# A change to a kernel

A Trainium2 kernel in raw Bass. Each change is traced through the code before it is run; then its result is given, and at the end why.

## The inputs

From the reference program:

~~~python
kernel_name = 'mk_seq_preln_d4_jaxref_r8_2510c3'
~~~

The reference program's inputs, by name, type and shape:

~~~text
L0_attn_hidden_states: float32 [8, 512, 128]
L0_attn_Wq: float32 [128, 128]
L0_attn_Wk: float32 [128, 128]
L0_attn_Wv: float32 [128, 128]
L0_attn_Wo: float32 [128, 128]
L0_ffn_Wv: float32 [128, 128]
L0_ffn_bv: float32 [128]
L0_ffn_Wg: float32 [8, 128]
L0_ffn_bg: float32 [8]
L0_ffn_Wp: float32 [8, 8, 128]
L0_ffn_alpha: float32 []
L0_ffn_g_r: float32 [8]
L0_ffn_b_r: float32 [8]
L0_ffn_g_c: float32 [8]
L0_ffn_b_c: float32 [8]
L0_ffn_W1: float32 [8, 32, 128]
L0_ffn_b1: float32 [8, 32]
L0_ffn_W2: float32 [8, 128, 32]
L0_ffn_b2: float32 [8, 128]
L1_attn_Wq: float32 [128, 128]
L1_attn_Wk: float32 [128, 128]
L1_attn_Wv: float32 [128, 128]
L1_attn_Wo: float32 [128, 128]
L1_attn_bo: float32 [128]
L1_attn_Wf: float32 [8, 64]
L1_attn_bf: float32 [64]
L1_ffn_router_w: float32 [16, 128]
L1_ffn_gate_up_proj: float32 [16, 128, 256]
L1_ffn_down_proj: float32 [16, 128, 128]
L1_ffn_shared_gate_w: float32 [512, 128]
L1_ffn_shared_up_w: float32 [512, 128]
L1_ffn_shared_down_w: float32 [128, 512]
L2_attn_WQ: float32 [128, 128]
L2_attn_WK: float32 [128, 128]
L2_attn_WV: float32 [128, 128]
L2_ffn_expert_sel: float32 [32, 128]
L2_ffn_keys: float32 [32, 128, 64]
L2_ffn_values: float32 [32, 64, 128]
L3_attn_norm1_w: float32 [128]
L3_attn_norm2_w: float32 [128]
L3_attn_dw_kernel: float32 [128, 1, 4]
L3_attn_dw_bias: float32 [128]
L3_attn_pw_w: float32 [128, 128]
L3_attn_pw_b: float32 [128]
L3_attn_x_proj_w: float32 [104, 8]
L3_attn_dt_proj_w: float32 [8, 8]
L3_attn_dt_proj_b: float32 [8]
L3_attn_A_log: float32 [16, 48]
L3_attn_out_proj_w: float32 [128, 128]
L3_attn_out_proj_b: float32 [128]
L3_attn_gate_w: float32 [256, 128]
L3_attn_up_w: float32 [256, 128]
L3_attn_down_w: float32 [128, 256]
L3_ffn_W_fc: float32 [512, 128]
L3_ffn_W_proj: float32 [128, 512]
~~~

## The kernel

This version passes the check below. Parts that the changes do not touch are left out, as marked.

~~~python
import numpy as np
import concourse.bass as bass
from concourse import mybir
from contextlib import ExitStack
NL = 8
D, T, NT = 128, 512, 4
BIGNEG = -1.7014118346046923e38
class Op:
    def __init__(self, eng, fn, waits, cost):
        self.eng, self.fn, self.waits, self.cost = eng, fn, waits, cost
        self.used, self.n, self.sem, self.end = False, 0, None, None
class Queues:
    NAMES = ("tensor", "vector", "scalar", "gpsimd", "sync")
    AFTER = dict(tensor=158, vector=92, scalar=116, gpsimd=26, sync=60)
    BEFORE = dict(tensor=72, vector=37, scalar=37, gpsimd=63, sync=70)
    def __init__(self):
        self.q = {e: [] for e in self.NAMES}
        self.free = {e: 0.0 for e in self.NAMES}
        self.into = None
    def put(self, eng, fn, *waits, sem=None, cost=100.0):
        flat = []
        for w in waits:
            flat += [w] if isinstance(w, Op) else [x for x in (w or []) if x is not None]
        for w in flat:
            w.used = True
        op = Op(eng, fn, flat, cost)
        op.sem = sem
        if self.into is None:
            self.place(op)
        else:
            self.into[eng].append(op)
        return op
    def start(self, op):
        t = self.free[op.eng]
        for w in op.waits:
            if w.end is None:
                return None
            t = max(t, w.end + self.BEFORE[op.eng])
        return t
    def place(self, op):
        t = self.start(op)
        self.free[op.eng] = t + (50.0 if op.sem is not None else op.cost)
        op.end = t + op.cost + self.AFTER[op.eng]
        self.q[op.eng].append(op)
    def merge(self, programs, ahead=120):
        held = [{e: [] for e in self.NAMES} for _ in programs]
        alive = [True] * len(programs)
        while True:
            for i, g in enumerate(programs):
                while alive[i] and sum(map(len, held[i].values())) < ahead:
                    self.into = held[i]
                    alive[i] = next(g, self) is not self
                    self.into = None
            best = None
            for i, h in enumerate(held):
                for e, ops in h.items():
                    if ops:
                        t = self.start(ops[0])
                        if t is not None and (best is None or t < best[0]):
                            best = (t, i, e)
            if best is None:
                break
            self.place(held[best[1]][best[2]].pop(0))
        assert not any(ops for h in held for ops in h.values())
    def number(self):
        for ops in self.q.values():
            n = 0
            for op in ops:
                if op.used and op.sem is None:
                    n += 1
                    op.n = n
# ... lines 72 to 89 left out
def program(nc, x_d, w_d, out_d, cols, groups):
    f32, bf16, f32r = mybir.dt.float32, mybir.dt.bfloat16, mybir.dt.float32r
    ALU, ACT, AX = mybir.AluOpType, mybir.ActivationFunctionType, mybir.AxisListType.X
    NB = x_d.shape[1] // T
    W = w_d.shape[1]
    Q = Queues()
    ctx = ExitStack()
    with ctx:
        def sb(name, shape, dt=f32):
            return ctx.enter_context(nc.sbuf_tensor(name, shape, dt))
        def sem(name):
            return ctx.enter_context(nc.semaphore(name))
        wt = sb("wt", [128, W])
        sems = {e: sem("s_" + e) for e in Q.q}
        def wv(name):
            a, b = cols[name]
            return wt[:, a:b]
        def width(ap):
            n = 1
            for z in ap.shape[1:]:
                n *= z
            return n
        def pe(fn, *w, cost):
            return Q.put("tensor", fn, *w, cost=cost)
        def dve(fn, *w, n=512):
            return Q.put("vector", fn, *w, cost=62 + 1.05 * n)
        def act(fn, *w, n=512, ptr=0):
            return Q.put("scalar", fn, *w, cost=52 + 0.833 * n + 93 * ptr)
        def pool(fn, *w, cost):
            return Q.put("gpsimd", fn, *w, cost=cost)
        def mm(out, l, r, start, stop, *w, loose=False):
            n = width(r)
            c = max(64, n) / 2.4
            if r.dtype == f32 or (r.dtype == f32r and n < 256):
                c *= 4
            if n < 64:
                c *= 1.3
            return pe(lambda e: e.matmul(out, l, r, start=start, stop=stop, skip_group_check=loose), *w, cost=c)
        def tr(out, i, *w):
            n = i.shape[0]
            return pe(lambda e: e.transpose(out, i, wv("ident")[0:n, 0:n]), *w, cost=n * 0.95)
        def tt(out, a, b, op, *w):
            return dve(lambda e: e.tensor_tensor(out, a, b, op), *w, n=width(out))
        def ptt(out, a, b, op, *w):
            n = width(out)
            return pool(lambda e: e.tensor_tensor(out, a, b, op), *w, cost=160 * n + 300 if op == POW else 170 + 2.06 * n)
        def ts(out, a, s1, op0, s2, op1, *w):
            n = width(out) // 2 + 58 * sum(not isinstance(z, (int, float, type(None))) for z in (s1, s2))
            if op1 is None:
                return dve(lambda e: e.tensor_scalar(out, a, s1, None, op0), *w, n=n)
            return dve(lambda e: e.tensor_scalar(out, a, s1, s2, op0, op1), *w, n=n)
        def cp(out, a, *w):
            return dve(lambda e: e.tensor_copy(out, a), *w, n=width(out))
        def stt(out, a, s, b, op0, op1, *w):
            return dve(lambda e: e.scalar_tensor_tensor(out, a, s, b, op0, op1), *w, n=width(out))
        def red(out, a, op, *w, neg=None):
            return dve(lambda e: e.tensor_reduce(out, a, AX, op, negate=neg), *w, n=width(a))
        def rcp(out, a, *w):
            return dve(lambda e: e.reciprocal(out, a), *w, n=8 * width(out))
        def ac(out, a, f, *w, **kw):
            ptr = sum(not isinstance(z, (int, float)) for z in kw.values())
            return act(lambda e: e.activation(out, a, f, **kw), *w, n=width(out), ptr=ptr)
        MUL, ADD, SUB, MAX, LT, POW = ALU.mult, ALU.add, ALU.subtract, ALU.max, ALU.is_lt, ALU.pow
        COPY, IDN, EXP, TANH, SQR, RELU, LN, ABS = (ACT.Copy, ACT.Identity, ACT.Exp, ACT.Tanh, ACT.Square,
                                                    ACT.Relu, ACT.Ln, ACT.Abs)
        xt = [sb(f"xt{i}", [128, T]) for i in range(4)]
        s_x = [sem(f"s_x{b}") for b in range(NB)]
        s_w = [sem(f"s_w{g}") for g in range(len(groups))]
        s_o = [sem(f"s_o{b}") for b in range(NB)]
        t_w, t_x = {}, {}
        def load_x(b, *w):
            dst = xt[b % 4]
            return Q.put("sync", lambda e: e.dma_start(dst[:, :], x_d[:, b * T:(b + 1) * T]), *w, sem=s_x[b], cost=2500)
        t_x[0] = load_x(0)
        for g, (a, b) in enumerate(groups):
            t_w[g] = Q.put("sync", lambda e, a=a, b=b: e.dma_start(wt[:, a:b], w_d[:, a:b]), t_w[g - 1] if g else None,
                           sem=s_w[g], cost=2000 + 2.9 * (b - a))
            if g == 0 and NB > 1:
                t_x[1] = load_x(1)
        for i in range(2, min(4, NB)):
            t_x[i] = load_x(i)
        identb = sb("identb", [128, 128], bf16)
        mqb = sb("mqb", [128, 128], bf16)
        half_b1 = sb("half_b1", [128, 2])
        wfs = sb("wfs", [128, 256], f32r)
        gb2 = sb("gb2", [128, 4])
        Wc = sb("Wc", [128, 4 * 128])
        cb = sb("cb", [128, 1])
        negA = sb("negA", [128, 6])
        sel8 = sb("sel8", [128, 256], bf16)
        sel32 = sb("sel32", [128, 2048], bf16)
        repr_ = sb("repr", [128, 1024], f32r)
        C = {}
        def bf3(dst1, dst2, dst3, src, r1, r2, *w):
            d = cp(dst1, src, *w)
            d = tt(r1, src, dst1, SUB, d)
            d = cp(dst2, r1, d)
            d = tt(r2, r1, dst2, SUB, d)
            return cp(dst3, r2, d)
        def consts(o):
            C["id"] = cp(identb[:, :], wv("ident"), t_w[0])
            C["mq"] = cp(mqb[:, :], wv("mneg"))
            C["b1"] = ts(half_b1[:, :], wv("b1"), 0.5, MUL, None, None, t_w[1])
            a0 = ac(gb2[:, 0:1], wv("alpha"), EXP, t_w[1], scale=-1.0)
            a1 = ts(gb2[:, 1:2], gb2[:, 0:1], 1.0, ADD, None, None, a0)
            a2 = rcp(gb2[:, 2:3], gb2[:, 1:2], a1)
            ts(wv("gc"), wv("gc"), gb2[:, 2:3], MUL, None, None, a2)
            C["gb"] = ts(wv("bc"), wv("bc"), gb2[:, 2:3], MUL, None, None, a2)
            def select(dst, n, i, *w):
                v = dst.rearrange("p (e f) -> p e f", f=i)
                b = lambda k: wv("ident")[:, k * n:k * n + n].unsqueeze(2).to_broadcast([128, n, i])
                d = tt(v, b(0), b(1), ADD, *w)
                return tt(v, v, b(2), ADD, d)
            C["sel8"] = select(sel8[:, :], 8, 32, t_w[0])
            yield
            lo, hi, raw = o.sm[:, 0:256], o.sm[:, 256:512], wv("a1f")
            d = cp(wfs[:, :], raw, t_w[2])
            d = tt(lo, raw, wfs[:, :].bitcast(f32), SUB, d)
            d = ts(hi, wfs[:, :].bitcast(f32), wv("hl")[:, 0:1], MUL, None, None, d)
            C["wfs"] = stt(wfs[:, :], lo, wv("hl")[:, 1:2], hi, MUL, ADD, d)
            yield
            C["sel32"] = select(sel32[:, :], 32, 64)
            yield
            for d_ in range(8):
                C["rep"] = cp(repr_[:, 128 * d_:128 * d_ + 128].rearrange("p (h j) -> p h j", j=8),
                              wv("ident").rearrange("p (h j) -> p h j", j=8)[:, :, d_:d_ + 1].to_broadcast([128, 16, 8]))
            for k in range(4):
                C["conv"] = ts(Wc[:, 128 * k:128 * k + 128], wv("pwT"), wv("dw")[:, k:k + 1], MUL, None, None, t_w[6])
            m = mm(o.P[3][:, 0:1], wv("pwT"), wv("dwb"), True, True, t_w[6], o.f[3])
            o.f[3] = C["cb"] = tt(cb[:, :], o.P[3][:, 0:1], wv("pwb"), ADD, m)
            c0 = ac(negA[:, :], wv("Alog"), EXP, t_w[6])
            C["A"] = ts(negA[:, :], negA[:, :], -1.0, MUL, None, None, c0)
            yield
        class S:
            pass
        NTILE = 19
        def stream(s):
            o = S()
            o.P = [ctx.enter_context(nc.psum_tensor(f"P{s}{i}", [128, 512], f32)) for i in range(4)]
            o.M = sb(f"M{s}", [128, NTILE * T])
            o.T = [o.M[:, i * T:(i + 1) * T] for i in range(NTILE)]
            o.up = sb(f"up{s}", [128, T + 3])
            o.sm = sb(f"sm{s}", [128, 560])
            o.st = sb(f"st{s}", [128, 40])
            o.i2 = dve(lambda e: e.memset(o.up[:, :], 0.0))
            o.t = None
            o.f = [None] * 4
            return o
        def tiles(o, a, b):
            return o.M[:, a * T:b * T]
        def bcol(ap):
            return ap.to_broadcast([128, 128])
        def v3(ap, a):
            return ap.rearrange("p (a b) -> p a b", a=a)
        def to_tokens(o, x, b, xtok, *w):
            for j in range(4):
                m = tr(o.P[b][:, 128 * j:128 * j + 128], x[:, 128 * j:128 * j + 128], *w, o.f[b])
            o.f[b] = a = ac(xtok[:, :], o.P[b][:, :], COPY, m)
            return a
        def to_features(o, xtok, b, dst, *w, scale=None):
            for j in range(4):
                m = tr(o.P[b][:, 128 * j:128 * j + 128], xtok[:, 128 * j:128 * j + 128], w[j if len(w) == 4 else 0], o.f[b])
# ... lines 252 to 256 left out
        XT = NTILE - 1
        def norm(o, x, t_in, dst):
            xk, st = o.T[XT], o.st
            a = to_tokens(o, x, 0, xk, t_in)
            b = [dve(lambda e, j=j: e.bn_stats(st[:, 6 * j:6 * j + 6], xk[:, 128 * j:128 * j + 128]), a, n=128)
                 for j in range(4)]
            for j in range(4):
                d = dve(lambda e, j=j: e.bn_aggr(st[:, 24 + 2 * j:26 + 2 * j], st[:, 6 * j:6 * j + 6]), b[j], n=8)
            d = ts(st[:, 32:36], st[:, 24:32].rearrange("p (j c) -> p j c", c=2)[:, :, 1], 1e-5, ADD, None, None, d)
            o.rs = p = ptt(st[:, 36:40], st[:, 32:36], wv("mhalf")[:, 0:4], POW, d)
            d = []
            for j in range(4):
                c = xk[:, 128 * j:128 * j + 128]
                d.append(ts(c, c, st[:, 24 + 2 * j:25 + 2 * j], SUB, st[:, 36 + j:37 + j], MUL, p))
            o.tt = d[3]
            o.t = to_features(o, xk, 1, dst, *d)
            yield
        def rms(o, xk, t_in, dst, gain, of_norm=False):
            st, y = o.st, o.T[XT - 1]
            if of_norm:
                d = tt(st[:, 0:4], st[:, 36:40], st[:, 36:40], MUL, o.rs)
                d = tt(st[:, 0:4], st[:, 0:4], st[:, 24:32].rearrange("p (j c) -> p j c", c=2)[:, :, 1], MUL, d)
                d = ts(st[:, 32:36], st[:, 0:4], 1e-6, ADD, None, None, d)
            else:
                for j in range(4):
                    c = xk[:, 128 * j:128 * j + 128]
                    d = dve(lambda e, j=j, c=c: e.tensor_tensor_reduce(
                        out=y[:, 128 * j:128 * j + 128], in0=c, in1=c, scale=1.0, scalar=0.0, op0=MUL, op1=ADD,
                        accum_out=st[:, 24 + j:25 + j]), t_in, n=150)
                d = ts(st[:, 32:36], st[:, 24:28], 1.0 / 128, MUL, 1e-6, ADD, d)
            p = ptt(st[:, 36:40], st[:, 32:36], wv("mhalf")[:, 0:4], POW, d)
            d = []
            for j in range(4):
                c = slice(128 * j, 128 * j + 128)
                d.append(ts(y[:, c], xk[:, c], st[:, 36 + j:37 + j], MUL, None, None, p, t_in))
            o.t = to_features(o, y, 1, dst, *d, scale=gain)
            yield
        def topk_left(o, vals, k, mx, rep, fill, t_in):
            for j in range(4):
                m = dve(lambda e, j=j: e.max(mx[:, j, :], vals[:, j, :]), t_in, n=40)
            m = dve(lambda e: e.memset(mx[:, :, k:8], -3.0e38), m, n=32)
            for j in range(4):
                r = dve(lambda e, j=j: e.match_replace(rep[:, j, :], mx[:, j, :], vals[:, j, :], fill), m, n=40)
            return m, r
        def heads_out(o, wo, oA, oB, oq, oT, low, t_last):
            P, f = o.P, o.f
            b2 = [oA, oB]
            for i in range(2):
# ... lines 305 to 309 left out
                if low is None:
                    d = rcp(rd, src[:, :, :, 8], m)
                else:
                    d = ts(rd, src[:, :, :, 8], low, MAX, None, None, m)
                    d = rcp(rd, rd, d)
                dst = oq[:, :].rearrange("p (w g h c) -> p w g h c", w=4, g=2, c=8)
                f[i] = to = tt(dst[:, :, i], src[:, :, :, 0:8], rd.unsqueeze(3).to_broadcast([128, 4, 8, 8]), MUL, d)
            t = to_features(o, oq, 2, oT[:, :], to)
            return mm(P[3][:, :], wo, oT[:, :], True, True, t, f[3])
        def attn0(o, x, t_in):
            P, f, Tt = o.P, o.f, o.T
            xn, q, oA, oB = Tt[0], Tt[1], Tt[XT], Tt[5]
            vam = tiles(o, 2, 5)[:, 0:1296]
            ks, kst, qst = o.R[0], o.R[1:3], o.R[3:5]
            PTg = [tiles(o, 6, 10), tiles(o, 10, 14)]
            pq = [Tt[14], Tt[15]]
            negm = o.sm[:, 64:128].rearrange("p (w h) -> p w h", w=4)
            tz = pool(lambda e: e.memset(vam, 0.0), t_in, cost=1500)
            blk = vam.rearrange("p (g h c) -> p g h c", g=2, c=81)
            tz = pool(lambda e: e.memset(blk[:, :, :, 8:9], 1.0), tz, cost=200)
            yield from norm(o, x, t_in, xn[:, :])
            for g in range(4):
                m = mm(P[1][0:96, 128 * g:128 * g + 128], wv("a0k")[:, 96 * g:96 * g + 96], xn[:, 0:128], True, True, o.t, f[1])
            a = ac(ks[0:96, :], P[1][0:96, :], COPY, m)
            f[1] = tks_ = tt(ks[64:96, :], P[1][64:96, :], ks.bitcast(f32)[64:96, :], SUB, a)
            m = mm(P[0][:, 0:128], xn[:, 0:128], wv("a0v"), True, True, f[0])
            f[0] = tv = cp(blk[:, :, :, 0:8], P[0][:, 0:128].rearrange("p (g h c) -> p g h c", g=2, c=8), m, tz)
            tqs, tks, used = [None] * 4, [None] * 4, [None] * 4
            def stacks(g, b):
                i = g % 2
                m = mm(P[b][0:96, :], wv("a0q")[:, 96 * g:96 * g + 96], xn[:, :], True, True, o.t, f[b])
                sc = float(8.0 ** -0.5)
                a = ac(qst[i][0:96, :], P[b][0:96, :], COPY, m, used[g - 2] if g > 1 else None, scale=sc)
                f[b] = tqs[g] = stt(qst[i][32:64, :], P[b][32:64, :], sc, qst[i].bitcast(f32)[32:64, :], MUL, SUB, a)
                args = (v3(kst[i][0:96, :], 4), ks.bitcast(f32)[0:96, 128 * g:128 * g + 128].unsqueeze(1).to_broadcast([96, 4, 128]),
                        wv("hms")[0:96, :].unsqueeze(2).to_broadcast([96, 4, 128]), MUL, tks_, used[g - 2] if g > 1 else None)
                tks[g] = ptt(*args) if g else tt(*args)
            stacks(0, 2)
            yield
            mq4 = mqb[:, :].unsqueeze(1).to_broadcast([128, 4, 128])
            pv = [None, None]
            units = [(g, w) for g in range(4) for w in range(4)]
            sb_ = [0, 1]
            te = {}
            last = [None, None]
            def score(n):
                g, w = units[n]
                b = n % 2
                used[g] = mm(P[b][:, :], qst[g % 2][0:96, 128 * w:128 * w + 128], kst[g % 2][0:96, :], True, False,
                             tqs[g], tks[g], f[b])
                m = mm(v3(P[b][:, :], 4), identb[:, :], mq4, False, True, C["id"], C["mq"])
                nm = negm[:, w, 4 * g:4 * g + 4]
                r = red(nm, v3(P[b][:, :], 4), MAX, m, neg=True)
                p = pq[n % 2]
                for h in range(4):
                    a = ac(p[:, 128 * h:128 * h + 128], P[b][:, 128 * h:128 * h + 128], EXP, r, te.get(n - 2),
                           bias=negm[:, w, 4 * g + h:4 * g + h + 1])
                f[b] = a
                return a
            nxt = score(0)
            yield
            for n, (g, w) in enumerate(units):
                cur = nxt
                if n < 15:
                    nxt = score(n + 1)
                yield
                p = pq[n % 2]
                PT = PTg[g % 2].rearrange("p (h w q) -> p h w q", h=4, w=4)
                tb = 3 if g < 2 else 2
                if w == 1 and g < 3:
                    stacks(g + 1, tb)
                for h in range(4):
                    m = tr(P[tb][:, 128 * h:128 * h + 128], p[:, 128 * h:128 * h + 128], cur, f[tb])
                te[n] = m
                if n % 2:
                    f[tb] = tp = cp(PT[:, :, w, :], v3(P[tb][:, :], 4), m, pv[g % 2])
                else:
                    f[tb] = tp = ac(PT[:, :, w, :], v3(P[tb][:, :], 4), COPY, m, pv[g % 2])
                tpp = (tp, tprev) if w else (tp,)
                tprev = tp
                yield
                if w == 3:
                    gg = g // 2
                    for h in range(4):
                        hh = 4 * (g % 2) + h
                        c = 648 * gg + 72 * hh
                        m = mm(P[2 + gg][0:72, :], vam[:, c:c + 72], PTg[g % 2][:, 512 * h:512 * h + 512],
                               hh == 0, hh == 7, *tpp, tv, f[2 + gg])
                    pv[g % 2] = last[gg] = m
                    if g == 1:
                        f[2] = a2 = ac(oA[0:72, :], P[2][0:72, :], COPY, m)
                    yield
            on = xn
            f[3] = a3 = ac(oB[0:72, :], P[3][0:72, :], COPY, last[1])
            for i, (z, a) in enumerate(((oA, a2), (oB, a3))):
                for w in range(4):
                    m = tr(P[i][:, 72 * w:72 * w + 72], z[0:72, 128 * w:128 * w + 128], a, f[i])
                src = P[i][:, 0:288].rearrange("p (w h c) -> p w h c", w=4, c=9)
                rd = o.sm[:, 32 * i:32 * i + 32].rearrange("p (w h) -> p w h", w=4)
                d = rcp(rd, src[:, :, :, 8], m)
                dst = on[:, :].rearrange("p (w g h c) -> p w g h c", w=4, g=2, c=8)
                f[i] = to = tt(dst[:, :, i], src[:, :, :, 0:8], rd.unsqueeze(3).to_broadcast([128, 4, 8, 8]), MUL, d)
            yield
            t = to_features(o, on, 2, q[:, :], to)
            m = mm(P[3][:, :], wv("a0o"), q[:, :], True, True, t, f[3])
            f[3] = o.t = tt(x, x, P[3][:, :], ADD, m)
            yield
        def silu_times(g, other, th, s, dst, t_g, t_oth, *fr):
            a = ac(th, g, TANH, t_g, *fr, scale=0.5)
            d = stt(s, th, 1.0, g, ADD, MUL, a)
            return d, stt(dst, s, 0.5, other, MUL, MUL, d, t_oth)
        def gates_to_rows(o, g, n, gp, r1, r2, b, dst, z, t_in):
            gv = gp.rearrange("p (j c) -> p j c", j=4)
            d = bf3(gv[:, :, 0:n], gv[:, :, n:2 * n], gv[:, :, 2 * n:3 * n], g, r1, r2, z, t_in)
            for j in range(4):
                m = mm(o.P[b][:, 128 * j:128 * j + 128], gv[:, j, :], identb[:, :], True, True, d, o.f[b])
            o.f[b] = a = ac(dst, o.P[b][:, :], COPY, m)
            return a
        def bfw(tile, i=0):
            return tile[:, 256 * i:256 * i + 256].bitcast(bf16)
        def ffn0(o, x, t_in):
            P, f, Tt, sm = o.P, o.f, o.T, o.sm
            xn, VT, rp, p2 = Tt[0], Tt[1], Tt[2], Tt[3]
# ... lines 433 to 441 left out
            def hidden(c):
                m = mm(P[3][:, :], wv("f0w1")[:, 128 * c:128 * c + 128], VT[:, :], True, True, f[3], tv)
                a0 = ac(hb[:, :], P[3][:, :], IDN, m, ts1[0], bias=wv("b1")[:, c:c + 1])
                f[3] = ta[c] = ac(th[:, :], P[3][:, :], TANH, a0, C["b1"], scale=0.5, bias=half_b1[:, c:c + 1])
            def swish(c):
                ts1[c] = stt(s1[c][:, :], th[:, :], 1.0, hb[:, :], ADD, MUL, ta[c])
# ... lines 448 to 511 left out
            yield
        def attn1(o, x, t_in):
            P, f, Tt = o.P, o.f, o.T
            xn, oA, oB = Tt[0], Tt[3], Tt[4]
# ... lines 516 to 529 left out
            def bank():
                nonlocal turn
                turn ^= 1
                return turn
            def stack(dst, w, g, *wait):
                b = bank()
                m = mm(P[b][0:96, :], wv(w)[:, 96 * g:96 * g + 96], xn[:, :], True, True, o.t, f[b])
                a = ac(dst[0:96, :], P[b][0:96, :], COPY, m, to, *wait)
                f[b] = d = tt(dst[32:64, :], P[b][32:64, :], dst.bitcast(f32)[32:64, :], SUB, a)
                return d
# ... lines 540 to 574 left out
            def qfeat(c):
                b, g = bank(), c // 2
                mq[g] = m = mm(P[b][:, :], wfs[0:98, 128 * (c % 2):128 * (c % 2) + 128], qst[g % 2][0:98, :], True, True,
                               tqs[g], to, f[b])
                f[b] = ta[c] = ac(qf[c % 2][:, :], P[b][:, :], RELU, m, used[c % 2])
# ... lines 580 to 595 left out
        def ffn1(o, x, t_in):
# ... lines 597 to 618 left out
            def routed():
                nonlocal txs, tmT
                txs = to_features(o, xk, 1, xs[:, :], d)
                for j in range(4):
                    m = mm(P[1][:, 128 * j:128 * j + 128], mp[:, 128 * j:128 * j + 128], identb[:, :], True, True, d2, f[1])
                f[1] = tmT = ac(mT, P[1][:, :], COPY, m)
            yield
            um = [None, None]
            tready = [None, None]
            def up(u):
                i = u % 2
                if u < 4:
# ... lines 631 to 655 left out
        def attn2(o, x, t_in):
# ... lines 657 to 668 left out
            f[1] = tk = ac(kT[:, :], P[1][:, :], COPY, m)
            ds_ = red(sm[:, 8:9], xn[:, :], ADD, tx)
            yield
            m = mm(P[2][:, 0:128], bcol(sm[:, 8:9]), wv("a2v"), True, True, ds_, f[2])
            f[2] = tvs = ac(Vs[:, 0:128], P[2][:, 0:128], COPY, m)
            k0 = [0, 96, 224, 320]
            for i in range(4):
                m = mm(P[3][:, 128 * i:128 * i + 128], xn[:, k0[i]:k0[i] + 128], wv("a2v"), True, True, f[3])
            f[3] = ac(vw[:, 0:4, :], v3(P[3][:, :], 4), COPY, m)
            yield
            for i in range(4):
                b = i // 2
                c = 192 * (i % 2)
                m = mm(P[b][:, c:c + 192], qT[:, 128 * i:128 * i + 128], kT[:, k0[i]:k0[i] + 192], True, True, tq, tk, f[b])
                if i % 2:
                    f[b] = d = tt(s_[:, i - 1:i + 1, :], v3(P[b][:, 0:384], 2),
                                  wv("bandm")[:, 192 * (i - 1):192 * (i + 1)].rearrange("p (i k) -> p i k", i=2), MUL, m)
            for i in range(4):
                m = mm(P[2][0:64, 128 * i:128 * i + 128], xn[:, k0[i] + 128:k0[i] + 192], wv("a2v"), True, True, f[2])
            f[2] = tvw = ac(vw[0:64, 4:8, :], v3(P[2][0:64, :], 4), COPY, m)
            yield
            d = red(sm[:, 12:16], s_, MAX, d, neg=True)
            a = ac(sm[:, 16:20], sm[:, 12:16], EXP, d)
            for i in range(4):
                a = ac(s_[:, i, :], s_[:, i, :], EXP, d, bias=sm[:, 12 + i:13 + i])
            d = tt(s_, s_, sm[:, 16:20].unsqueeze(2).to_broadcast([128, 4, 192]), SUB, a)
            d = red(sm[:, 20:24], s_, ADD, d)
            d = stt(sm[:, 24:28], sm[:, 16:20], 512.0, sm[:, 20:24], MUL, ADD, d)
            d = rcp(sm[:, 28:32], sm[:, 24:28], d)
            d = tt(sm[:, 32:36], sm[:, 16:20], sm[:, 28:32], MUL, d)
            d = tt(s_, s_, sm[:, 28:32].unsqueeze(2).to_broadcast([128, 4, 192]), MUL, d)
            for i in range(4):
                dd = ts(dg[:, i, :], wv("ident"), sm[:, 32 + i:33 + i], MUL, None, None, d)
# ... lines 702 to 715 left out
            yield
        def ffn2(o, x, t_in):
            P, f, Tt, sm = o.P, o.f, o.T, o.sm
            xn = Tt[0]
# ... lines 720 to 738 left out
            def key(c):
                m = mm(P[2][:, :], wv("f2k")[:, 128 * c:128 * c + 128], xn[:, :], True, True, f[2], tx)
                f[2] = trl[c % 4] = ac(rl[c % 4][:, :], P[2][:, :], RELU, m, th[c - 4] if c > 3 else None)
            def gate(c):
                b = (1, 3)[c % 2]
                m = mm(P[b][:, :], sel32[:, 128 * c:128 * c + 128], gT, True, True, tgT, f[b], C["sel32"])
                f[b] = th[c] = tt(hg[c % 2][:, :], rl[c % 4][:, :], P[b][:, :], MUL, m, trl[c % 4], um[c % 2])
# ... lines 746 to 762 left out
        def attn3(o, x, t_in):
            P, f, Tt, sm = o.P, o.f, o.T, o.sm
            xn, xh = Tt[0], Tt[1]
            dt, du = Tt[2], Tt[3]
            r_ = lambda z: z.bitcast(f32r)
            dr = o.R[0:4]
            Bc = [Tt[4], Tt[5], Tt[6], Tt[7], Tt[17], Tt[18]]
            dub, aa, bb, xg = [Tt[8], Tt[9]], [Tt[10], Tt[11], Tt[12]], [Tt[13], Tt[14], Tt[15]], Tt[16]
            up = o.up[:, :]
            yield from norm(o, x, t_in, xn[:, :])
            tx = o.t
            yield from rms(o, Tt[XT], o.tt, up[:, 3:3 + T], wv("n1w"), of_norm=True)
            for k in range(4):
                m = mm(P[0][:, :], Wc[:, 128 * k:128 * k + 128], up[:, k:k + T], k == 0, k == 3, o.t, o.i2, f[0],
                       C["conv"], C["cb"])
            f[0] = th_ = ac(xh[:, :], P[0][:, :], IDN, m, bias=cb[:, 0:1])
            yield
            m = mm(P[1][:, :], wv("dtx"), xh[:, :], True, True, th_, f[1])
            f[1] = a = ac(Tt[10][:, :], P[1][:, :], COPY, m)
            m = mm(P[2][:, :], wv("dtp"), Tt[10][:, :], True, True, a, f[2])
            f[2] = tb = ac(Tt[11][:, :], P[2][:, :], IDN, m, bias=wv("dtb"))
            a = ac(Tt[12][:, :], Tt[11][:, :], ABS, tb)
            az = ac(Tt[12][:, :], Tt[12][:, :], EXP, a, scale=-1.0)
            dw = ts(Tt[13][:, :], Tt[12][:, :], 1.0, ADD, None, None, az)
            act(lambda e: e.preload_act_table_set("natural_log_exp_and_others"), n=1500)
            al = ac(Tt[14][:, :], Tt[13][:, :], LN, dw)
            ae = ac(Tt[15][:, :], Tt[14][:, :], EXP, al, scale=-1.0)
            for c in range(6):
                b = 1 + c % 2
# ... lines 792 to 803 left out
            NR = 3
# ... lines 805 to 808 left out
            def rep(d_, j):
                R = repr_[:, 128 * d_:128 * d_ + 128]
                mm(P[0][:, :], R, dr[j], True, False, d2 if j else d1, f[0], C["rep"])
                return mm(P[0][:, :], R, dr[j + 1], False, True)
            def rep_dt(d_, m):
                f[0] = tdtr[d_] = ac(dtr[d_ % 2][:, :], P[0][:, :], COPY, m, udt[d_ % 2])
            def rep_du(d_, m):
                f[0] = tdub[d_] = ac(dub[d_ % 2][:, :], P[0][:, :], COPY, m, udu[d_ % 2])
            def out_y(d_):
                xm[0] = mm(P[3][:, :], wv("sumd")[:, 8 - d_:136 - d_], xg[:, :], d_ == 0, d_ == 7, txg[d_], f[3])
                return xm[0]
            def gather(n, ts_):
# ... lines 821 to 824 left out
                if c == 5:
                    f[g] = m
            def times_x(d_, m):
                f[1 + d_ % 2] = txg[d_] = tt(xg[:, :], xh[:, :], P[1 + d_ % 2][:, :], MUL, m, xm[0])
            rep_dt(0, rep(0, 0))
# ... lines 830 to 882 left out
        def ffn3(o, x, t_in):
# ... lines 884 to 888 left out
            tr_ = [None, None]
            def up(c):
                i = c % 2
                b = 2 + i
                m = mm(P[b][:, :], wv("f3c")[:, 128 * c:128 * c + 128], xn[:, :], True, True, tx, f[b], t_w[7])
                f[b] = a = ac(r[i][:, :], P[b][:, :], RELU, m, um[i])
                tr_[i] = ac(r[i][:, :], r[i][:, :], SQR, a)
# ... lines 896 to 902 left out
            f[0] = a = ac(n0[:, :], P[0][:, :], COPY, m, scale=-1.0)
            d_acc = ts(accu[:, :], n0[:, :], -1.0, LT, None, None, a)
            cur, d = n0, a
            yield
            for k in range(4):
                nx = n1[k % 2]
                d1 = stt(tmp[:, :], cur[:, :], 0.9, n0[:, :], MUL, ADD, d, d_acc)
                d = stt(nx[:, :], cur[:, :], -1.0, tmp[:, :], LT, ADD, d1)
                d_acc = stt(accu[:, :], nx[:, :], -1.0, accu[:, :], LT, ADD, d, d_acc)
                cur = nx
                yield
            o.t = stt(x, accu[:, :], 0.2, x, MUL, ADD, d_acc)
            yield
        LAYERS = [attn0, ffn0, attn1, ffn1, attn2, ffn2, attn3, ffn3][:NL]
        t_out = []
        def run(s, o):
            if s == 0:
                yield from consts(o)
            for b in todo:
                x = xt[b % 4][:, :]
                t = [t_x[b], o.t]
                for layer in LAYERS:
                    yield from layer(o, x, t)
                    t = o.t
                tout = Q.put("sync", lambda e, x=x, b=b: e.dma_start(out_d[:, b * T:(b + 1) * T], x), t, sem=s_o[b],
                             cost=2500)
                t_out.append(tout)
                if b + 4 < NB:
                    t_x[b + 4] = load_x(b + 4, tout)
                yield
        todo = iter(range(NB))
        streams = [stream(s) for s in range(2)]
        for s, o in enumerate(streams):
            o.xr = sb(f"xr{s}", [128, 5 * T], f32r)
            o.R = [o.xr[:, i * T:(i + 1) * T] for i in range(5)]
        Q.merge([run(s, streams[s]) for s in range(2)])
        Q.put("sync", lambda e: e.nop(), *t_out)
        Q.number()
        block = ctx.enter_context(nc.Block())
        @block.sync
        def _(e):
            Q.emit(e, "sync", sems)
        @block.tensor
        def _(e):
            Q.emit(e, "tensor", sems)
        @block.vector
        def _(e):
            Q.emit(e, "vector", sems)
        @block.scalar
        def _(e):
            Q.emit(e, "scalar", sems)
        @block.gpsimd
        def _(e):
            Q.emit(e, "gpsimd", sems)
def layout(I):
    f = np.float32
    cols, parts, groups, at = {}, [], [], 0
    def add(name, a):
        nonlocal at
        a = np.asarray(a, f)
        full = np.zeros((128, a.shape[1]), f)
        full[:a.shape[0]] = a
        cols[name] = (at, at + a.shape[1])
        parts.append(full)
        at += a.shape[1]
    def group():
        groups.append((groups[-1][1] if groups else 0, at))
    def lhs(w):
        return np.ascontiguousarray(np.asarray(w).T)
    def rows(v):
        return np.broadcast_to(np.asarray(v).reshape(1, -1), (128, np.asarray(v).size))
    def col(v, n=1):
        return np.tile(np.asarray(v).reshape(-1), n).reshape(-1, 1)
    def bd(blk):
        blk = np.asarray(blk)
        n = blk.shape[1]
        z = np.zeros((128, 16 * n), f)
        for h in range(16):
            z[8 * h:8 * h + 8, n * h:n * h + n] = blk
        return z
    def chunks(w):
        w = np.asarray(w)
        c = w.shape[0] // 128
        return w.reshape(c, 128, w.shape[1]).transpose(1, 0, 2).reshape(128, -1)
    def thrice(w):
        return np.concatenate([w[:, 32 * (i // 3):32 * (i // 3) + 32] for i in range(12)], 1)
# ... lines 989 to 1027 left out
    wf[96:98] = np.tile(np.asarray(I["L1_attn_bf"]), 4)
    add("a1f", wf)
    hl = np.zeros((128, 2), f)
    hl[0:64, 0] = hl[96, 0] = hl[64:96, 1] = hl[97, 1] = 1
    add("hl", hl)
    km = np.zeros((128, 4, 72), f)
    for c in range(4):
        km[0:64, c, 18 * c:18 * c + 9] = 1
# ... lines 1036 to 1041 left out
    add("f1sd", chunks(lhs(I["L1_ffn_shared_down_w"])))
    add("f1gu", np.asarray(I["L1_ffn_gate_up_proj"]).transpose(1, 0, 2).reshape(128, -1))
    add("f1d", np.asarray(I["L1_ffn_down_proj"]).transpose(1, 0, 2).reshape(128, -1))
    group()
    for n, k in (("a2q", "WQ"), ("a2k", "WK"), ("a2v", "WV")):
        add(n, np.asarray(I["L2_attn_" + k]))
    band = np.zeros((128, 4, 192), f)
    for i, k0 in enumerate((0, 96, 224, 320)):
        q, k = 128 * i + p[:, None], k0 + np.arange(192)[None]
        band[:, i] = ((q - k <= 32) & (k - q <= 31)).astype(f)
    add("bandm", band.reshape(128, -1))
    group()
    add("f2s", lhs(I["L2_ffn_expert_sel"]))
    add("f2k", np.asarray(I["L2_ffn_keys"]).transpose(1, 0, 2).reshape(128, -1))
    add("f2v", chunks(np.asarray(I["L2_ffn_values"]).reshape(2048, 128)))
    group()
    add("n1w", col(I["L3_attn_norm1_w"]))
    add("n2w", col(I["L3_attn_norm2_w"]))
    add("dw", np.asarray(I["L3_attn_dw_kernel"]).reshape(128, 4))
    add("dwb", col(I["L3_attn_dw_bias"]))
    add("pwT", lhs(I["L3_attn_pw_w"]))
    add("pwb", col(I["L3_attn_pw_b"]))
    xw = np.asarray(I["L3_attn_x_proj_w"])
    add("dtx", bd(xw[0:8].T))
# ... lines 1066 to 1083 left out
def kernel(**inputs):
# ... lines 1085 to 1087 left out
    B = x.shape[0]
# ... lines 1089 to 1092 left out
    x_d = nc.dram_tensor("in_x", xT.shape, f32, kind="ExternalInput").ap()
    w_d = nc.dram_tensor("in_w", w.shape, f32, kind="ExternalInput").ap()
    out_d = nc.dram_tensor("out_0", xT.shape, f32, kind="ExternalOutput").ap()
# ... lines 1096 to 1100 left out
~~~

## The check

Each version is built for the chip and then run in the instruction-level simulator with its race detector on. The run must end, and the outputs must be finite and agree with the reference within bounds. A version can fail by a data race, a semaphore race, a deadlock, NaN or inf, wrong values, a read of memory that it has not written, or a refusal by the build. The simulator fills memory that was never written with NaN and refuses most reads of bytes that still belong to an earlier tile.

## Change 1, to the kernel above

~~~diff
--- before.py
+++ after.py
@@ -152,13 +152,13 @@
         MUL, ADD, SUB, MAX, LT, POW = ALU.mult, ALU.add, ALU.subtract, ALU.max, ALU.is_lt, ALU.pow
         COPY, IDN, EXP, TANH, SQR, RELU, LN, ABS = (ACT.Copy, ACT.Identity, ACT.Exp, ACT.Tanh, ACT.Square,
                                                     ACT.Relu, ACT.Ln, ACT.Abs)
-        xt = [sb(f"xt{i}", [128, T]) for i in range(4)]
+        xt = [sb(f"xt{i}", [128, T]) for i in range(3)]
         s_x = [sem(f"s_x{b}") for b in range(NB)]
         s_w = [sem(f"s_w{g}") for g in range(len(groups))]
         s_o = [sem(f"s_o{b}") for b in range(NB)]
         t_w, t_x = {}, {}
         def load_x(b, *w):
-            dst = xt[b % 4]
+            dst = xt[b % 3]
             return Q.put("sync", lambda e: e.dma_start(dst[:, :], x_d[:, b * T:(b + 1) * T]), *w, sem=s_x[b], cost=2500)
         t_x[0] = load_x(0)
         for g, (a, b) in enumerate(groups):
@@ -166,7 +166,7 @@
                            sem=s_w[g], cost=2000 + 2.9 * (b - a))
             if g == 0 and NB > 1:
                 t_x[1] = load_x(1)
-        for i in range(2, min(4, NB)):
+        for i in range(2, min(3, NB)):
             t_x[i] = load_x(i)
         identb = sb("identb", [128, 128], bf16)
         mqb = sb("mqb", [128, 128], bf16)
@@ -186,40 +186,44 @@
             d = cp(dst2, r1, d)
             d = tt(r2, r1, dst2, SUB, d)
             return cp(dst3, r2, d)
-        def consts(o):
-            C["id"] = cp(identb[:, :], wv("ident"), t_w[0])
-            C["mq"] = cp(mqb[:, :], wv("mneg"))
-            C["b1"] = ts(half_b1[:, :], wv("b1"), 0.5, MUL, None, None, t_w[1])
-            a0 = ac(gb2[:, 0:1], wv("alpha"), EXP, t_w[1], scale=-1.0)
-            a1 = ts(gb2[:, 1:2], gb2[:, 0:1], 1.0, ADD, None, None, a0)
-            a2 = rcp(gb2[:, 2:3], gb2[:, 1:2], a1)
-            ts(wv("gc"), wv("gc"), gb2[:, 2:3], MUL, None, None, a2)
-            C["gb"] = ts(wv("bc"), wv("bc"), gb2[:, 2:3], MUL, None, None, a2)
-            def select(dst, n, i, *w):
-                v = dst.rearrange("p (e f) -> p e f", f=i)
-                b = lambda k: wv("ident")[:, k * n:k * n + n].unsqueeze(2).to_broadcast([128, n, i])
-                d = tt(v, b(0), b(1), ADD, *w)
-                return tt(v, v, b(2), ADD, d)
-            C["sel8"] = select(sel8[:, :], 8, 32, t_w[0])
-            yield
-            lo, hi, raw = o.sm[:, 0:256], o.sm[:, 256:512], wv("a1f")
-            d = cp(wfs[:, :], raw, t_w[2])
-            d = tt(lo, raw, wfs[:, :].bitcast(f32), SUB, d)
-            d = ts(hi, wfs[:, :].bitcast(f32), wv("hl")[:, 0:1], MUL, None, None, d)
-            C["wfs"] = stt(wfs[:, :], lo, wv("hl")[:, 1:2], hi, MUL, ADD, d)
-            yield
-            C["sel32"] = select(sel32[:, :], 32, 64)
-            yield
-            for d_ in range(8):
-                C["rep"] = cp(repr_[:, 128 * d_:128 * d_ + 128].rearrange("p (h j) -> p h j", j=8),
-                              wv("ident").rearrange("p (h j) -> p h j", j=8)[:, :, d_:d_ + 1].to_broadcast([128, 16, 8]))
-            for k in range(4):
-                C["conv"] = ts(Wc[:, 128 * k:128 * k + 128], wv("pwT"), wv("dw")[:, k:k + 1], MUL, None, None, t_w[6])
-            m = mm(o.P[3][:, 0:1], wv("pwT"), wv("dwb"), True, True, t_w[6], o.f[3])
-            o.f[3] = C["cb"] = tt(cb[:, :], o.P[3][:, 0:1], wv("pwb"), ADD, m)
-            c0 = ac(negA[:, :], wv("Alog"), EXP, t_w[6])
-            C["A"] = ts(negA[:, :], negA[:, :], -1.0, MUL, None, None, c0)
-            yield
+        def select(dst, n, i):
+            v = dst.rearrange("p (e f) -> p e f", f=i)
+            b = lambda k: wv("ident")[:, k * n:k * n + n].unsqueeze(2).to_broadcast([128, n, i])
+            d = tt(v, b(0), b(1), ADD, t_w[0])
+            return tt(v, v, b(2), ADD, d)
+        def consts(o, layer):
+            if layer in C:
+                return
+            C[layer] = True
+            if layer == "attn0":
+                C["id"] = cp(identb[:, :], wv("ident"), t_w[0])
+                C["mq"] = cp(mqb[:, :], wv("mneg"))
+            if layer == "ffn0":
+                C["b1"] = ts(half_b1[:, :], wv("b1"), 0.5, MUL, None, None, t_w[1])
+                a0 = ac(gb2[:, 0:1], wv("alpha"), EXP, t_w[1], scale=-1.0)
+                a1 = ts(gb2[:, 1:2], gb2[:, 0:1], 1.0, ADD, None, None, a0)
+                a2 = rcp(gb2[:, 2:3], gb2[:, 1:2], a1)
+                ts(wv("gc"), wv("gc"), gb2[:, 2:3], MUL, None, None, a2)
+                C["gb"] = ts(wv("bc"), wv("bc"), gb2[:, 2:3], MUL, None, None, a2)
+                C["sel8"] = select(sel8[:, :], 8, 32)
+            if layer == "attn1":
+                lo, hi, raw = o.sm[:, 0:256], o.sm[:, 256:512], wv("a1f")
+                d = cp(wfs[:, :], raw, t_w[2])
+                d = tt(lo, raw, wfs[:, :].bitcast(f32), SUB, d)
+                d = ts(hi, wfs[:, :].bitcast(f32), wv("hl")[:, 0:1], MUL, None, None, d)
+                C["wfs"] = stt(wfs[:, :], lo, wv("hl")[:, 1:2], hi, MUL, ADD, d)
+            if layer == "ffn2":
+                C["sel32"] = select(sel32[:, :], 32, 64)
+            if layer == "attn3":
+                for d_ in range(8):
+                    C["rep"] = cp(repr_[:, 128 * d_:128 * d_ + 128].rearrange("p (h j) -> p h j", j=8),
+                                  wv("ident").rearrange("p (h j) -> p h j", j=8)[:, :, d_:d_ + 1].to_broadcast([128, 16, 8]))
+                for k in range(4):
+                    C["conv"] = ts(Wc[:, 128 * k:128 * k + 128], wv("pwT"), wv("dw")[:, k:k + 1], MUL, None, None, t_w[6])
+                m = mm(o.P[3][:, 0:1], wv("pwT"), wv("dwb"), True, True, t_w[6], o.f[3])
+                o.f[3] = C["cb"] = tt(cb[:, :], o.P[3][:, 0:1], wv("pwb"), ADD, m)
+                c0 = ac(negA[:, :], wv("Alog"), EXP, t_w[6])
+                C["A"] = ts(negA[:, :], negA[:, :], -1.0, MUL, None, None, c0)
         class S:
             pass
         NTILE = 19
@@ -228,10 +232,8 @@
             o.P = [ctx.enter_context(nc.psum_tensor(f"P{s}{i}", [128, 512], f32)) for i in range(4)]
             o.M = sb(f"M{s}", [128, NTILE * T])
             o.T = [o.M[:, i * T:(i + 1) * T] for i in range(NTILE)]
-            o.up = sb(f"up{s}", [128, T + 3])
             o.sm = sb(f"sm{s}", [128, 560])
             o.st = sb(f"st{s}", [128, 40])
-            o.i2 = dve(lambda e: e.memset(o.up[:, :], 0.0))
             o.t = None
             o.f = [None] * 4
             return o
@@ -320,85 +322,81 @@
             P, f, Tt = o.P, o.f, o.T
             xn, q, oA, oB = Tt[0], Tt[1], Tt[XT], Tt[5]
             vam = tiles(o, 2, 5)[:, 0:1296]
-            ks, kst, qst = o.R[0], o.R[1:3], o.R[3:5]
-            PTg = [tiles(o, 6, 10), tiles(o, 10, 14)]
-            pq = [Tt[14], Tt[15]]
+            ks, kst, qst = o.R[0], o.R[1:3], o.R[3:7]
+            PT, pq = Tt[6:8], Tt[8:10]
             negm = o.sm[:, 64:128].rearrange("p (w h) -> p w h", w=4)
-            tz = pool(lambda e: e.memset(vam, 0.0), t_in, cost=1500)
+            tz = pool(lambda e: e.memset(vam, 0.0), t_in, cost=1200)
             blk = vam.rearrange("p (g h c) -> p g h c", g=2, c=81)
-            tz = pool(lambda e: e.memset(blk[:, :, :, 8:9], 1.0), tz, cost=200)
+            tz = pool(lambda e: e.memset(blk[:, :, :, 8:9], 1.0), tz, cost=110)
             yield from norm(o, x, t_in, xn[:, :])
             for g in range(4):
                 m = mm(P[1][0:96, 128 * g:128 * g + 128], wv("a0k")[:, 96 * g:96 * g + 96], xn[:, 0:128], True, True, o.t, f[1])
             a = ac(ks[0:96, :], P[1][0:96, :], COPY, m)
             f[1] = tks_ = tt(ks[64:96, :], P[1][64:96, :], ks.bitcast(f32)[64:96, :], SUB, a)
-            m = mm(P[0][:, 0:128], xn[:, 0:128], wv("a0v"), True, True, f[0])
-            f[0] = tv = cp(blk[:, :, :, 0:8], P[0][:, 0:128].rearrange("p (g h c) -> p g h c", g=2, c=8), m, tz)
             tqs, tks, used = [None] * 4, [None] * 4, [None] * 4
-            def stacks(g, b):
-                i = g % 2
+            def stack_q(g):
+                b = 2 + g % 2
                 m = mm(P[b][0:96, :], wv("a0q")[:, 96 * g:96 * g + 96], xn[:, :], True, True, o.t, f[b])
                 sc = float(8.0 ** -0.5)
-                a = ac(qst[i][0:96, :], P[b][0:96, :], COPY, m, used[g - 2] if g > 1 else None, scale=sc)
-                f[b] = tqs[g] = stt(qst[i][32:64, :], P[b][32:64, :], sc, qst[i].bitcast(f32)[32:64, :], MUL, SUB, a)
-                args = (v3(kst[i][0:96, :], 4), ks.bitcast(f32)[0:96, 128 * g:128 * g + 128].unsqueeze(1).to_broadcast([96, 4, 128]),
+                a = ac(qst[g][0:96, :], P[b][0:96, :], COPY, m, scale=sc)
+                f[b] = tqs[g] = stt(qst[g][32:64, :], P[b][32:64, :], sc, qst[g].bitcast(f32)[32:64, :], MUL, SUB, a)
+            def spread_k(g):
+                args = (v3(kst[g % 2][0:96, :], 4),
+                        ks.bitcast(f32)[0:96, 128 * g:128 * g + 128].unsqueeze(1).to_broadcast([96, 4, 128]),
                         wv("hms")[0:96, :].unsqueeze(2).to_broadcast([96, 4, 128]), MUL, tks_, used[g - 2] if g > 1 else None)
                 tks[g] = ptt(*args) if g else tt(*args)
-            stacks(0, 2)
+            stack_q(0)
+            spread_k(0)
+            spread_k(1)
+            m = mm(P[3][:, 0:128], xn[:, 0:128], wv("a0v"), True, True, f[3])
+            f[3] = tv = cp(blk[:, :, :, 0:8], P[3][:, 0:128].rearrange("p (g h c) -> p g h c", g=2, c=8), m, tz)
             yield
             mq4 = mqb[:, :].unsqueeze(1).to_broadcast([128, 4, 128])
-            pv = [None, None]
-            units = [(g, w) for g in range(4) for w in range(4)]
-            sb_ = [0, 1]
-            te = {}
-            last = [None, None]
+            te, tp, pv, tm = [None] * 16, [None] * 16, [None] * 16, [None] * 16
             def score(n):
-                g, w = units[n]
+                g, w = n // 4, n % 4
                 b = n % 2
-                used[g] = mm(P[b][:, :], qst[g % 2][0:96, 128 * w:128 * w + 128], kst[g % 2][0:96, :], True, False,
+                used[g] = mm(P[b][:, :], qst[g][0:96, 128 * w:128 * w + 128], kst[g % 2][0:96, :], True, False,
                              tqs[g], tks[g], f[b])
-                m = mm(v3(P[b][:, :], 4), identb[:, :], mq4, False, True, C["id"], C["mq"])
-                nm = negm[:, w, 4 * g:4 * g + 4]
-                r = red(nm, v3(P[b][:, :], 4), MAX, m, neg=True)
-                p = pq[n % 2]
+                tm[n] = mm(v3(P[b][:, :], 4), identb[:, :], mq4, False, True, C["id"], C["mq"])
+                if w == 3 and g < 2:
+                    spread_k(g + 2)
+            def weigh(n):
+                g, w = n // 4, n % 4
+                b = n % 2
+                r = red(negm[:, w, 4 * g:4 * g + 4], v3(P[b][:, :], 4), MAX, tm[n], neg=True)
                 for h in range(4):
-                    a = ac(p[:, 128 * h:128 * h + 128], P[b][:, 128 * h:128 * h + 128], EXP, r, te.get(n - 2),
-                           bias=negm[:, w, 4 * g + h:4 * g + h + 1])
-                f[b] = a
-                return a
-            nxt = score(0)
-            yield
-            for n, (g, w) in enumerate(units):
-                cur = nxt
-                if n < 15:
-                    nxt = score(n + 1)
-                yield
-                p = pq[n % 2]
-                PT = PTg[g % 2].rearrange("p (h w q) -> p h w q", h=4, w=4)
-                tb = 3 if g < 2 else 2
-                if w == 1 and g < 3:
-                    stacks(g + 1, tb)
+                    f[b] = ac(pq[b][:, 128 * h:128 * h + 128], P[b][:, 128 * h:128 * h + 128], EXP, r,
+                              te[n - 2] if n > 1 else None, bias=negm[:, w, 4 * g + h:4 * g + h + 1])
+            def values(n):
+                g, w = n // 4, n % 4
                 for h in range(4):
-                    m = tr(P[tb][:, 128 * h:128 * h + 128], p[:, 128 * h:128 * h + 128], cur, f[tb])
-                te[n] = m
-                if n % 2:
-                    f[tb] = tp = cp(PT[:, :, w, :], v3(P[tb][:, :], 4), m, pv[g % 2])
-                else:
-                    f[tb] = tp = ac(PT[:, :, w, :], v3(P[tb][:, :], 4), COPY, m, pv[g % 2])
-                tpp = (tp, tprev) if w else (tp,)
-                tprev = tp
-                yield
-                if w == 3:
-                    gg = g // 2
-                    for h in range(4):
-                        hh = 4 * (g % 2) + h
-                        c = 648 * gg + 72 * hh
-                        m = mm(P[2 + gg][0:72, :], vam[:, c:c + 72], PTg[g % 2][:, 512 * h:512 * h + 512],
-                               hh == 0, hh == 7, *tpp, tv, f[2 + gg])
-                    pv[g % 2] = last[gg] = m
-                    if g == 1:
-                        f[2] = a2 = ac(oA[0:72, :], P[2][0:72, :], COPY, m)
-                    yield
+                    hh = 4 * (g % 2) + h
+                    c = 648 * (g // 2) + 72 * hh
+                    pv[n] = mm(P[3][0:72, 128 * w:128 * w + 128], vam[:, c:c + 72], PT[n % 2][:, 128 * h:128 * h + 128],
+                               hh == 0 and w == 0, hh == 7, tp[n], tv, f[3], loose=True)
+            for n in range(2):
+                score(n)
+                weigh(n)
+                yield
+            for g in range(1, 4):
+                stack_q(g)
+            for n in range(16):
+                for h in range(4):
+                    te[n] = tr(P[2][:, 128 * h:128 * h + 128], pq[n % 2][:, 128 * h:128 * h + 128], f[n % 2], f[2])
+                w8 = pv[n - 2] if n > 1 else None
+                f[2] = tp[n] = cp(PT[n % 2][:, :], P[2][:, :], te[n], w8) if n % 2 else ac(PT[n % 2][:, :], P[2][:, :], COPY,
+                                                                                          te[n], w8)
+                if n < 14:
+                    score(n + 2)
+                    weigh(n + 2)
+                if n:
+                    values(n - 1)
+                if n == 8:
+                    f[3] = a2 = ac(oA[0:72, :], P[3][0:72, :], COPY, pv[7])
+                yield
+            values(15)
+            last = [None, pv[15]]
             on = xn
             f[3] = a3 = ac(oB[0:72, :], P[3][0:72, :], COPY, last[1])
             for i, (z, a) in enumerate(((oA, a2), (oB, a3))):
@@ -682,7 +680,7 @@
                 m = mm(P[b][:, c:c + 192], qT[:, 128 * i:128 * i + 128], kT[:, k0[i]:k0[i] + 192], True, True, tq, tk, f[b])
                 if i % 2:
                     f[b] = d = tt(s_[:, i - 1:i + 1, :], v3(P[b][:, 0:384], 2),
-                                  wv("bandm")[:, 192 * (i - 1):192 * (i + 1)].rearrange("p (i k) -> p i k", i=2), MUL, m)
+                                  wv("bandm")[:, 96 * (i - 1):96 * (i - 1) + 384].rearrange("p (i k) -> p i k", i=2), MUL, m)
             for i in range(4):
                 m = mm(P[2][0:64, 128 * i:128 * i + 128], xn[:, k0[i] + 128:k0[i] + 192], wv("a2v"), True, True, f[2])
             f[2] = tvw = ac(vw[0:64, 4:8, :], v3(P[2][0:64, :], 4), COPY, m)
@@ -768,12 +766,13 @@
             dr = o.R[0:4]
             Bc = [Tt[4], Tt[5], Tt[6], Tt[7], Tt[17], Tt[18]]
             dub, aa, bb, xg = [Tt[8], Tt[9]], [Tt[10], Tt[11], Tt[12]], [Tt[13], Tt[14], Tt[15]], Tt[16]
-            up = o.up[:, :]
+            up = tiles(o, 8, 10)
+            i2 = pool(lambda e: e.memset(up[:, 0:3], 0.0), t_in, cost=100)
             yield from norm(o, x, t_in, xn[:, :])
             tx = o.t
             yield from rms(o, Tt[XT], o.tt, up[:, 3:3 + T], wv("n1w"), of_norm=True)
             for k in range(4):
-                m = mm(P[0][:, :], Wc[:, 128 * k:128 * k + 128], up[:, k:k + T], k == 0, k == 3, o.t, o.i2, f[0],
+                m = mm(P[0][:, :], Wc[:, 128 * k:128 * k + 128], up[:, k:k + T], k == 0, k == 3, o.t, i2, f[0],
                        C["conv"], C["cb"])
             f[0] = th_ = ac(xh[:, :], P[0][:, :], IDN, m, bias=cb[:, 0:1])
             yield
@@ -916,25 +915,24 @@
         LAYERS = [attn0, ffn0, attn1, ffn1, attn2, ffn2, attn3, ffn3][:NL]
         t_out = []
         def run(s, o):
-            if s == 0:
-                yield from consts(o)
             for b in todo:
-                x = xt[b % 4][:, :]
-                t = [t_x[b], o.t]
+                x = xt[b % 3][:, :]
+                t = [t_x[b], o.t, t_w[0]]
                 for layer in LAYERS:
+                    consts(o, layer.__name__)
                     yield from layer(o, x, t)
                     t = o.t
                 tout = Q.put("sync", lambda e, x=x, b=b: e.dma_start(out_d[:, b * T:(b + 1) * T], x), t, sem=s_o[b],
                              cost=2500)
                 t_out.append(tout)
-                if b + 4 < NB:
-                    t_x[b + 4] = load_x(b + 4, tout)
+                if b + 3 < NB:
+                    t_x[b + 3] = load_x(b + 3, tout)
                 yield
         todo = iter(range(NB))
         streams = [stream(s) for s in range(2)]
         for s, o in enumerate(streams):
-            o.xr = sb(f"xr{s}", [128, 5 * T], f32r)
-            o.R = [o.xr[:, i * T:(i + 1) * T] for i in range(5)]
+            o.xr = sb(f"xr{s}", [128, 7 * T], f32r)
+            o.R = [o.xr[:, i * T:(i + 1) * T] for i in range(7)]
         Q.merge([run(s, streams[s]) for s in range(2)])
         Q.put("sync", lambda e: e.nop(), *t_out)
         Q.number()
@@ -1045,9 +1043,9 @@
     group()
     for n, k in (("a2q", "WQ"), ("a2k", "WK"), ("a2v", "WV")):
         add(n, np.asarray(I["L2_attn_" + k]))
-    band = np.zeros((128, 4, 192), f)
-    for i, k0 in enumerate((0, 96, 224, 320)):
-        q, k = 128 * i + p[:, None], k0 + np.arange(192)[None]
+    band = np.zeros((128, 3, 192), f)
+    for i, at_ in enumerate((0, 32, 64)):
+        q, k = at_ + p[:, None], np.arange(192)[None]
         band[:, i] = ((q - k <= 32) & (k - q <= 31)).astype(f)
     add("bandm", band.reshape(128, -1))
     group()
~~~

### Trace

1. The diff in order.
- `xt` goes from 4 to 3 buffers, with `b % 3`, `min(3, NB)` and `b + 3`.
- `consts` becomes a per-layer call guarded by `C[layer]`. It touches `o.sm`, `o.P[3]`, `gb2`, `wfs`, `sel8`, `sel32`, `repr_`, `Wc` and `negA`.
- `o.up` and `o.i2` are removed.
- attn0 gets `qst` over R[3:7], `PT` in tiles 6-7 and `pq` in tiles 8-9. Transposes go to P[2] and values to P[3], window by window with `loose=True`.
- attn2 and layout shrink `bandm` from 4 to 3 blocks.
- attn3 takes `up` from tiles 8-9, with a Pool memset of 3 columns.
- `run` adds `t_w[0]` to `t`, and `xr` grows from 5T to 7T.

2. x buffers. Loads 0, 1 and 2 are issued at the start. Stream 0 takes b=0 and stream 1 takes b=1. The end of b=0 puts `load_x(3, tout)` into slot 0, behind the store that reads it. The next take is b=2, already loaded; b=3 finds `t_x[3]`. Could b=4 be taken before b=1 has ended? That needs one stream two whole tiles ahead, while `merge` places the earliest-starting op and generates about 120 ops ahead. A missing key is therefore improbable. Each load has its own `s_x[b]`, so no increments mix.

3. Space. `xr` adds 2·2·2048 = 8192 bytes. `xt` gives back 2048, the two `up` buffers 2·515·4 = 4120, and `bandm` 768. The net growth is 1256 bytes per partition. The full total cannot be formed because W depends on omitted lines of layout.

4. Lazy constants. Can one stream read a constant that the other has not produced? Ops get their waits when generated, and the first caller fills `C` before either stream generates that layer's readers. `score` waits `C["id"], C["mq"]`, `hidden` waits `C["b1"]`, `gate` waits `C["sel32"]`, the convolution waits `C["conv"], C["cb"]`, and `rep` waits `C["rep"]`. Users of `wfs`, `sel8`, `gb` and `A` lie partly in omitted lines. A layer name such as "attn0" collides with no constant key. `start` returns None for an unplaced dependency, and dependencies always point to earlier-generated ops, so `merge` finds no cycle.

5. The removed early waits. The old `consts` made the tensor queue wait `t_w[6]` at the head of stream 0. Which waits now protect the weights? Group 0 is protected by the new `t_w[0]` in `t`, carried by the first transposes. ffn0 and attn1 constants wait `t_w[1]` and `t_w[2]`, attn3 waits `t_w[6]`, and ffn3 `up` waits `t_w[7]` itself. The first weight reads of ffn0, attn1, ffn1, attn2 and ffn2 are in omitted lines, so this stays a residual risk. The old head wait held stream 0's ops back; stream 1 ops could be placed before it, which suggests that the layers carry waits of their own.

6. `o.sm` as scratch in attn1 constants. Could ffn0 still be reading it? `lo` and `hi` are written by VectorE, behind that stream's ffn0 vector ops in a FIFO queue. If ffn0 ends as attn0 does, with a vector add waiting for its last matmul, its readers are upstream of that wait. ffn0's tail is omitted. Afterwards `norm` puts its `bn_stats` behind the `stt` that reads `lo` and `hi`. attn3's constant matmul into P[3] waits `o.f[3]`, and `o.f[3]` becomes the reader `C["cb"]`.

7. attn0 setup. `stack_q(0)` uses P[2]; the a0v matmul uses P[3] and leaves `f[3] = tv`. `stack_q(1)` takes P[3] after `tv`, `stack_q(2)` takes P[2], and `stack_q(3)` takes P[3] after the previous `stt`. The four `qst` are separate buffers, so the dropped `used` wait is not needed; reuse on the next x tile is behind `o.t`. Rows 0:96 are written and rows 0:96 read. `kst` has two: `spread_k(2)` is emitted in `score(3)` with `used[0]` just set to that matmul, and `spread_k(3)` in `score(7)` with `used[1]`. `score(8)` waits `tks[2]`.

8. The loop by hand.
- n=0: transposes wait `f[0]` (`weigh(0)`'s last EXP) and `f[2]` (`stack_q(2)`). ScalarE copies to PT[0]. `score(2)` into P[0] waits `f[0]`, and `weigh(2)` overwrites pq[0] after `te[0]`.
- n=1: the copy goes to PT[1], followed by `values(0)`.
- n=2: PT[0] is rewritten after `pv[0]`, which n=1 set.
- n=7: PT[1] waits `pv[5]`, set at n=6.
- n=15: no score remains; `values(14)` runs, then `values(15)` after the loop.

At iteration n, `f[n%2]` is still `weigh(n)`, since `weigh(n+2)` comes later in the body.

9. Accumulation in P[3]. Do windows 1 to 3 lack a needed start? `values(0)`, h=0 has start true and clears the bits of the whole 2 KiB bank on three quadrants (72 rows), as the Trainium skill's PSUM page says. Windows 1-3 then find clear bits on their own 128 columns, so their first matmul overwrites and the later ones add. For g=1, hh is 4..7 and every matmul adds. No other start lands in P[3] meanwhile, because `stack_q(1)` and `stack_q(3)` precede `values(0)` in the tensor queue. `loose=True` skips the group check.

10. The handover at n=8. `values(7)` is emitted, then `a2` copies P[3] to oA behind `pv[7]`. `values(8)` at n=9 waits `f[3] = a2` and has g%2=0, w=0, h=0, so it starts afresh. The same wait keeps TensorE off the bank during the ScalarE read. `a3` waits `pv[15]`, and the output projection into P[3] waits `a3`.

11. Tile overlap in attn0: vam occupies 1296 columns of tiles 2-4, oB tile 5, PT 6-7, pq 8-9, oA tile 18. Tile 18's normalised tokens were consumed before `o.t`. negm is `sm` 64:128 and `rd` is 0:64. All are disjoint. Each PT slice [keys, queries] meets its 72-column vam window, so the sum equals the old 512-wide product.

12. `bandm`. The required offsets 128i−k0 are 0, 32, 32, 64. At i=1 the slice is 0:384, blocks at 0 and 32. At i=3 it is 192:576, blocks at 32 and 64. The values match, and 576 columns exist.

13. attn3 `up`. Columns 0:3 come from Pool after `t_in`, columns 3:515 from `rms`. The last read, k=3, covers 3:515. The matmuls wait both `o.t` and `i2`. Later `dub` writes of tile 8 wait a `rep` matmul fed by results derived from the convolution. Pool writes SBUF, which is legal. The removed `o.up` is not named in the remaining printed code.

14. No fault appears in the printed lines. The riskiest new access is the unstarted window accumulation in P[3] across the refill at n=8; it is closed by `hh == 0 and w == 0` together with `f[3] = a2`. What remains open is the unseen weight waits, first for a data race, and then the total space. The forecast is a pass.

Verdict before the run: it passes the check (chance of passing: 77 in 100).

### Result

The version passed the check.

## Why change 1 passed

A near version read memory that it had not written, or went out of bounds:

~~~text
RuntimeError: Attempt to read data for sbuf tensor wt (id: 6) accessed memory that's uninitialized
~~~

From that version to this one:

~~~diff
--- before.py
+++ after.py
@@ -918,5 +918,5 @@
             for b in todo:
                 x = xt[b % 3][:, :]
-                t = [t_x[b], o.t]
+                t = [t_x[b], o.t, t_w[0]]
                 for layer in LAYERS:
                     consts(o, layer.__name__)
~~~

The easiest place to break was the first TensorE read of the identity. `norm` calls `to_tokens`, whose `tr` reads `wv("ident")` in `wt` and waits only for `t_in` and `o.f[b]`. Those columns of `wt` arrive by DMA, and the load that `C["id"]` waits for before it reads them is `t_w[0]`. In the near version `t = [t_x[b], o.t]` names the x load and `o.t`, which is None on a stream's first tile, and no weight load. `C["id"]` does wait for `t_w[0]`, but it runs on VectorE and does not hold TensorE. The message reports an uninitialized read of `wt`. The reader is likely one of these transposes; the message does not name the instruction. The passing version adds `t_w[0]` to `t`, and the first transposes carry it.

The earlier kernel had `consts` ahead of stream 0's layers, and its matmul waits `t_w[6]`. Since `t_w[g]` waits `t_w[g - 1]`, that also covered group 0 for stream 0's later TensorE work. Stream 1 had no such printed wait; its x load is issued after group 0. The DMA page says that two DMAs are not ordered by issue and that only the full completion semaphore shows landed data. The rule comes from the message and that page.

The trace in hindsight. The forecast was right. Step 5 decided it: it saw the removed `t_w[6]` wait and named `t_w[0]` as the cover for group 0. Step 14 then ranked the P[3] accumulation as the riskiest access, while the near run points to the weight wait. 

Step 2 rested on an estimate of how `merge` shares the tiles; a stream far ahead could also miss `t_x[3]`, and the run shows only that this did not occur at the tested size. Steps 4, 5, 6 and 13 leaned partly on left-out lines. The pass settles the open space total and shows that no unseen weight read failed in this simulated run. It does not settle chip timing.

To carry over. When constant setup moves from the head of a program into its layers, list the waits that leave the queue with it and check that each engine's first read of the weight tile waits for that weight load, directly or through an op or DMA ordered after it, since a wait that only another engine makes does not cover it.
